# A change to a kernel

A Trainium2 kernel in raw Bass. Each change is traced through the code before it is run; then its result is given, and at the end why.

## The inputs

From the reference program:

~~~python
kernel_name = 'mk_perceiver_d1_seqx_r4_4cc269'
~~~

The reference program's inputs, by name, type and shape:

~~~text
x: float32 [8, 64, 512]
ctx_2048: float32 [8, 1601, 512]
L0_xattn_ln_w: float32 [512]
L0_xattn_ln_b: float32 [512]
L0_xattn_wq: float32 [2048, 512]
L0_xattn_wq_scale: float32 []
L0_xattn_q_in_scale: float32 [512]
L0_xattn_wqx: float32 [2048, 512]
L0_xattn_wqx_scale: float32 []
L0_xattn_qx_in_scale: float32 [512]
L0_xattn_wk: float32 [1024, 512]
L0_xattn_wk_scale: float32 []
L0_xattn_k_in_scale: float32 [512]
L0_xattn_wv: float32 [1024, 512]
L0_xattn_wv_scale: float32 []
L0_xattn_v_in_scale: float32 [512]
L0_xattn_w_kv_x: float32 [2048, 512]
L0_xattn_qln_w: float32 [128]
L0_xattn_qln_b: float32 [128]
L0_xattn_kln_w: float32 [128]
L0_xattn_kln_b: float32 [128]
L0_xattn_qxln_w: float32 [128]
L0_xattn_qxln_b: float32 [128]
L0_xattn_kxln_w: float32 [128]
L0_xattn_kxln_b: float32 [128]
L0_xattn_wproj: float32 [512, 4096]
L0_xattn_proj_w_scale: float32 []
L0_xattn_proj_in_scale: float32 []
L0_xattn_proj_smooth: float32 [4096]
L0_attn_w_qkv: float32 [512, 8192]
L0_attn_w_z: float32 [512, 4096]
L0_attn_w_b: float32 [512, 32]
L0_attn_w_a: float32 [512, 32]
L0_attn_conv_w: float32 [8192, 4]
L0_attn_dt_bias: float32 [32]
L0_attn_a_log: float32 [32]
L0_attn_norm_w: float32 [128]
L0_attn_w_out: float32 [4096, 512]
L0_ffn_gate_w: float32 [8, 512]
L0_ffn_w1: float32 [8, 1024, 512]
L0_ffn_w2: float32 [8, 512, 1024]
L0_ffn_w3: float32 [8, 1024, 512]
~~~

## The kernel

This version passes the check below. Parts that the changes do not touch are left out, as marked.

~~~python
import numpy as np
import concourse.bass as bass
from concourse import mybir
from contextlib import ExitStack
fp32 = mybir.dt.float32
f32r = mybir.dt.float32r
bf16 = mybir.dt.bfloat16
u16 = mybir.dt.uint16
ALU = mybir.AluOpType
ACT = mybir.ActivationFunctionType
AX = mybir.AxisListType
NB, SC, D = 8, 1601, 512
NEG = -1.0e30
VEC = {"ln_w": 0, "ln_b": 4, "s_q": 8, "s_qx": 12, "s_k": 16, "s_v": 20, "qln_w": 24, "qln_b": 25,
       "kln_w": 26, "kln_b": 27, "qxln_w": 28, "qxln_b": 29, "kxln_w": 30, "kxln_b": 31,
       "smooth": 32, "conv": 64, "norm_w": 320}
NVEC = 321
ROW = {"dt_bias": 0, "a_log": 32, "wq": 64, "wqx": 65, "wk": 66, "wv": 67, "pin": 68, "pw": 69}
NROW = 134
KIND = (0, 0, 0, 0, 1, 1, 1, 1, 2, 2, 3, 3)
NBLK = 15
ROWW = 528
TILES = [(128 * i, 128) for i in range(12)] + [(1536, 65)]
SCALE = 1.0 / float(np.sqrt(128.0))
class Steps:
    def __init__(self, sem):
        self.sem, self.n = sem, 0
# ... lines 28 to 33 left out
        self.sem, self.base = sem, base
    def at(self, n):
        return self.sem, self.base + n
def program(nc, x_in, vec_in, row_in, const_in, wattn_in, wk_in, wv_in, ctxt_in, ctxr_in, ctxn_in, wproj_in,
            wqkv_in, wz_in, wba_in, wout_in, gate_in, route_in, spare_in, moe_in, out):
    top = ExitStack()
    with top:
        def sem(name):
            return top.enter_context(nc.semaphore(name))
        def sems(name, n):
            return [sem(f"{name}{i}") for i in range(n)]
        def stack_sb(stack):
            return lambda name, shape, dt=fp32: stack.enter_context(nc.sbuf_tensor(name, shape, dt))
        def dram(name, shape):
            return nc.dram_tensor(name, shape, fp32, kind="Internal").ap()
# ... lines 49 to 60 left out
        ident, ubd = (cst[:, i, :] for i in range(2))
# ... lines 62 to 70 left out
        ps = top.enter_context(nc.psum_tensor("ps", [128, 4096], fp32))
        def bank(i, n=1):
            return ps[:, 512 * i:512 * (i + n)]
        def three(pe, dst, lh, ll, rh, rl, first, last):
            pe.matmul(dst, lh, rh, start=first, stop=False)
            pe.matmul(dst, lh, rl, start=False, stop=False)
            return pe.matmul(dst, ll, rh, start=False, stop=last)
        dv_step, ac_step, pe_step = sem("dv_step"), sem("ac_step"), sem("pe_step")
        vs, cs, ts = Steps(dv_step), Steps(ac_step), Steps(pe_step)
# ... lines 80 to 116 left out
        proj = sem("proj")
        hn_var, hn_rs, hn_nm = sem("hn_var"), sem("hn_rs"), sem("hn_nm")
        hn_ac, hn_dv = sem("hn_ac"), sem("hn_dv")
        turned, heads_out, vv_out = sem("turned"), sem("heads_out"), sem("vv_out")
# ... lines 121 to 356 left out
        sb2 = stack_sb(s2)
# ... lines 358 to 362 left out
        cnh = sb2("cnh", [128, 13, 512], f32r)
        cnl = sb2("cnl", [128, 13, 512], f32r)
        pth = sb2("pth", [128, 13, 128], f32r)
        ptl = sb2("ptl", [128, 13, 128], f32r)
        kf = sb2("kf", [128, 8, SC])
        qb = sb2("qb", [128, 8, 128])
        pr = sb2("pr", [128, 2, SC])
        cnr = pr[:, 1, 0:1024].rearrange("p (a n) -> p a n", a=2)
        pc = sb2("pc", [128, 512])
        xo = sb2("xo", [128, 2, 128])
        kn = pr[:, 0, 0:1024].rearrange("p (g d) -> p g d", g=8)
        kn0 = sb2("kn0", [128, 8, 128])
        sm = sb2("sm", [128, 8])
        mx, nb, rsum, rinv = (sm[:, 2 * k:2 * k + 2] for k in range(4))
        s2.close()
        s12.close()
        d_wv, d_qb = sem("d_wv"), sem("d_qb")
# ... lines 380 to 384 left out
        ct_high, ct_low, cn_high, cn_low = sem("ct_high"), sem("ct_low"), sem("cn_high"), sem("cn_low")
# ... lines 386 to 411 left out
        S = bank(0, 4).rearrange("p (g q t) -> p g q t", g=8, q=4)[:, :, 0:4:3, :]
# ... lines 413 to 468 left out
        def split_ctxt_dv(dv, n):
            w = TILES[n % 13][1]
            dv.wait_ge(ct_high, n + 1)
            dv.tensor_tensor(ctl[:, n % 2, :, 0:w], ctr[:, n % 3, :, 0:w], cth[:, n % 2, :, 0:w].bitcast(fp32),
                             ALU.subtract).then_inc(ct_low, 1)
        def split_ctxt_ac(ac, n):
            w = TILES[n % 13][1]
            ac.wait_ge(d_ct[n % 3], 16 * (n // 3 + 1))
            if n >= 2:
                ac.wait_ge(kx_done, n - 1)
            ac.activation(cth[:, n % 2, :, 0:w], ctr[:, n % 3, :, 0:w], ACT.Copy).then_inc(ct_high, 1)
# ... lines 480 to 517 left out
                    split_ctxt_ac(ac, 1)
        kx_done, kx_var, kx_rs, kx_nm = sem("kx_done"), sem("kx_var"), sem("kx_rs"), sem("kx_nm")
        kn_ac, kn_dv, k_turned, k_out = sem("kn_ac"), sem("kn_dv"), sem("k_turned"), sem("k_out")
        scored, neg_max, p_exp, p_turned = sem("scored"), sem("neg_max"), sem("p_exp"), sem("p_turned")
        p_high, p_low, pv_done, pc_out = sem("p_high"), sem("p_low"), sem("pv_done"), sem("pc_out")
        pc_turned, pcT_out, xo_done, xo_out = sem("pc_turned"), sem("pcT_out"), sem("xo_done"), sem("xo_out")
        KSET = [(0, 2, 6)[(i + 2) % 3] for i in range(13)]
        def ctxn_load(sp, n):
            b, i = divmod(n, 13)
            o, w = TILES[i]
            if n >= 2:
                sp.wait_ge(cn_low, n - 1)
            if b > 0 and i < 2:
                sp.wait_ge(p_turned, 32 * b)
            sp.dma_start(cnr[0:w, n % 2, :], ctxn_in[b, o:o + w, :]).then_inc(d_cn[n % 2], 16)
        def qb_load(sp, b):
            if b > 0:
                sp.wait_ge(scored, 16 * b)
            sp.dma_start(qb[:, :, :].rearrange("p g (h s) -> p g h s", h=2), qx_d[b]).then_inc(d_qb, 16)
        def xo_store(sp, b, g):
            sp.wait_ge(xo_out, 8 * b + g + 1)
            sp.dma_start(cat_d[16 + 2 * g:18 + 2 * g, :, 64 * b:64 * b + 64].rearrange("c p s -> p c s"),
                         xo[:, g % 2, :].rearrange("p (c s) -> p c s", c=2)).then_inc(d_xo[g % 2], 16)
        def s3_sp(sp):
# ... lines 542 to 555 left out
            for b in range(NB):
# ... lines 557 to 569 left out
                for g in range(8):
# ... lines 571 to 584 left out
                    if b == 7 and g == 7:
                        sp.wait_ge(pv_done, 64)
                        pw_load(sp, 2)
                        pw_load(sp, 3)
                    if g > 0:
                        xo_store(sp, b, g - 1)
        def kx_pe(pe, n, parts=(0, 1)):
            b, i = divmod(n, 13)
            w, s = TILES[i][1], n % 2
            if parts[0] == 0:
                pe.wait_ge(ct_low, n + 1)
                if n == 0:
                    pe.wait_ge(wk_low, 4)
                    pe.wait_ge(self_co[1], 4)
                elif i == 0:
                    pe.wait_ge(kn_ac, n)
                    pe.wait_ge(kn_dv, n)
                elif i in (1, 2):
                    if b == 0:
                        pe.wait_ge(self_sub, 4)
                    else:
                        pe.wait_ge(p_exp, 8 * b)
                elif i == 3 and b > 0:
                    pe.wait_ge(xo_out, 8 * b)
                else:
                    pe.wait_ge(kn_ac, n - 2)
                    pe.wait_ge(kn_dv, n - 2)
            for part in parts:
                for c in range(4):
                    f = three(pe, bank(KSET[i] + part)[0:w, :], cth[:, s, c, 0:w], ctl[:, s, c, 0:w],
                              wkh[:, c, 512 * part:512 * part + 512], wkl[:, c, 512 * part:512 * part + 512], c == 0, c == 3)
            if parts[-1] == 1:
                f.then_inc(kx_done, 1)
        def kx_turn_pe(pe, n):
            b, i = divmod(n, 13)
            w = TILES[i][1]
            src = kn if i else kn0
            pe.wait_ge(kn_ac, n + 1)
            pe.wait_ge(kn_dv, n + 1)
            for p in range(2):
                if n == 0:
                    pe.wait_ge(self_co[0], 4)
                elif i == 0:
                    pe.wait_ge(p_low, 32 * b - 1 + p)
                else:
                    pe.wait_ge(k_out, 2 * (n - 1) + p + 1)
                for g in range(4):
                    f = pe.transpose(bank(4 + p)[:, 128 * g:128 * g + w], src[0:w, 4 * p + g, :], ident[0:w, 0:w])
                f.then_inc(k_turned, 1)
        def score_pe(pe, b, g, w):
            m = 8 * b + g
            if w == 0:
                if g == 0:
                    pe.wait_ge(d_qb, 16 * (b + 1))
                    pe.wait_ge(kn_ac, 13 * b + 11)
                    pe.wait_ge(kn_dv, 13 * b + 11)
                else:
                    pe.wait_ge(p_exp, m)
            if w == 2 and g == 0:
                pe.wait_ge(kn_ac, 13 * b + 12)
                pe.wait_ge(kn_dv, 13 * b + 12)
            if g == 0:
                pe.wait_ge(k_out, 2 * (13 * b + min(4 * w + 3, 12)) + 2)
            o, width = 512 * w, min(512, SC - 512 * w)
            f = pe.matmul(ps[:, o:o + width], qb[:, g, :], kf[:, g, o:o + width], start=True, stop=True)
            if w >= 2:
                f.then_inc(scored, 1)
        def p_turn_pe(pe, b, g, parts):
            m, s = 8 * b + g, g % 2
            for w in parts:
                if w == 0:
                    pe.wait_ge(p_exp, m + 1)
                if w >= 2:
                    pe.wait_ge(p_low, 4 * m + w - 1)
                elif g > 0:
                    pe.wait_ge(p_low, 4 * (m - 1) + w + 3)
                else:
                    pe.wait_ge(k_out, 2 * (13 * b + 12) + w + 1)
                for i in range(4 * w, min(4 * w + 4, 13)):
                    o, n = TILES[i]
                    f = pe.transpose(bank(4 + w % 2)[0:n, 128 * (i % 4):128 * (i % 4) + 128], pr[:, s, o:o + n], ident)
                f.then_inc(p_turned, 1)
        def pv_pe(pe, b, g):
            m = 8 * b + g
            if m > 0:
                pe.wait_ge(pc_out, m)
            for i in range(13):
                w = TILES[i][1]
                if g == 0:
                    pe.wait_ge(cn_low, 13 * b + i + 1)
                if i % 4 == 0:
                    pe.wait_ge(p_low, 4 * m + i // 4 + 1)
                f = three(pe, bank(6), pth[0:w, i, :], ptl[0:w, i, :], cnh[0:w, i, :], cnl[0:w, i, :], i == 0, i == 12)
            f.then_inc(pv_done, 1)
        def pc_turn_pe(pe, m):
            pe.wait_ge(pc_out, m + 1)
            if m > 0:
                pe.wait_ge(xo_out, m)
            for c in range(4):
                f = pe.transpose(bank(7)[:, 128 * c:128 * c + 128], pc[:, 128 * c:128 * c + 128], ident)
            f.then_inc(pc_turned, 1)
        def xo_pe(pe, m):
            g = m % 8
            pe.wait_ge(pcT_out, m + 1)
            if m == 0:
                pe.wait_ge(d_wv, 32)
            for c in range(4):
                f = pe.matmul(bank(7)[:, 0:128], wv[:, c, 128 * g:128 * g + 128], pcT[:, c, :], start=c == 0, stop=c == 3)
            f.then_inc(xo_done, 1)
        def s3_pe(pe):
            kx_pe(pe, 0)
            for b in range(NB):
# ... lines 697 to 702 left out
                        xo_pe(pe, 8 * b - 1)
                    if i > 1:
                        kx_turn_pe(pe, n - 2)
                score_pe(pe, b, 0, 0)
                score_pe(pe, b, 0, 1)
                kx_turn_pe(pe, 13 * b + 11)
                score_pe(pe, b, 0, 2)
                kx_turn_pe(pe, 13 * b + 12)
                if b + 1 < NB:
                    kx_pe(pe, 13 * b + 13, (0,))
                score_pe(pe, b, 0, 3)
                if b + 1 < NB:
                    kx_pe(pe, 13 * b + 13, (1,))
                for g in range(8):
                    m = 8 * b + g
                    p_turn_pe(pe, b, g, (0, 1))
                    if g + 1 < 8:
                        for w in range(4):
                            score_pe(pe, b, g + 1, w)
                    p_turn_pe(pe, b, g, (2, 3))
                    if g == 0:
                        last = 13 * b + (14 if b + 1 < NB else 13)
                        pe.wait_ge(kn_ac, last)
                        pe.wait_ge(kn_dv, last)
                    else:
                        pc_turn_pe(pe, m - 1)
                    pv_pe(pe, b, g)
                    if g > 0:
                        xo_pe(pe, m - 1)
        def kx_stats_dv(dv, n):
            b, i = divmod(n, 13)
            w, s = TILES[i][1], i % 4
            src = bank(KSET[i], 2)[0:w, :]
            dv.wait_ge(kx_done, n + 1)
            for g in range(8):
                t = vs(dv.bn_stats(bns[0:w, s, g, :], src[:, 128 * g:128 * g + 128]))
            dv.wait_ge(dv_step, t)
            for g in range(8):
                t = vs(dv.bn_aggr(mv[0:w, s, g, :], bns[0:w, s, g, :]))
            dv.wait_ge(dv_step, t)
            dv.tensor_scalar(nv[0:w, s, :], mv[0:w, s, :, 1], 1e-5, None, ALU.add).then_inc(kx_var, 1)
        def kn_free(eng, n):
            b, i = divmod(n, 13)
            if i == 0 and b > 0:
                eng.wait_ge(k_turned, 2 * (n - 13) + 2)
            elif i == 1 and b > 0:
                eng.wait_ge(k_turned, 2 * (n - 2) + 2)
                eng.wait_ge(p_turned, 32 * b - 4)
            elif i > 1:
                eng.wait_ge(k_turned, 2 * (n - 1) + 2)
        def kx_norm_dv(dv, n):
            b, i = divmod(n, 13)
            w, s = TILES[i][1], i % 4
            src = bank(KSET[i], 2)[0:w, :]
            dst = kn if i else kn0
            dv.wait_ge(kx_rs, n + 1)
            dv.scalar_tensor_tensor(nmr[0:w, s, :], mv[0:w, s, :, 0], -1.0, rs[0:w, s, :],
                                    ALU.mult, ALU.mult).then_inc(kx_nm, 1)
            kn_free(dv, n)
            for g in range(4, 8):
                f = dv.tensor_scalar(dst[0:w, g, :], src[:, 128 * g:128 * g + 128], mv[0:w, s, g, 0:1],
                                     rs[0:w, s, g:g + 1], ALU.subtract, ALU.mult)
            f.then_inc(kn_dv, 1)
        def split_ctxn_dv(dv, n):
            i = n % 13
            w = TILES[i][1]
            dv.wait_ge(cn_high, n + 1)
            dv.tensor_tensor(cnl[0:w, i, :], cnr[0:w, n % 2, :], cnh[0:w, i, :].bitcast(fp32),
                             ALU.subtract).then_inc(cn_low, 1)
        def softmax_dv(dv, b, g):
            m, s = 8 * b + g, g % 2
            dv.wait_ge(scored, 2 * m + 2)
            t = vs(dv.tensor_reduce(mx[:, s:s + 1], ps[:, 0:SC], AX.X, ALU.max))
            dv.wait_ge(dv_step, t)
            dv.tensor_scalar(nb[:, s:s + 1], mx[:, s:s + 1], -SCALE, None, ALU.mult).then_inc(neg_max, 1)
        def rinv_dv(dv, b, g):
            s = g % 2
            dv.wait_ge(p_exp, 8 * b + g + 1)
            return vs(dv.reciprocal(rinv[:, s:s + 1], rsum[:, s:s + 1]))
        def p_low_dv(dv, b, g, parts):
            m = 8 * b + g
            for w in parts:
                n = 65 if w == 3 else 128
                q = min(4, 13 - 4 * w)
                src = bank(4 + w % 2)[0:n, 0:128 * q].rearrange("p (i q) -> p i q", i=q)
                dv.wait_ge(p_high, 4 * m + w + 1)
                dv.tensor_tensor(ptl[0:n, 4 * w:4 * w + q, :], src, pth[0:n, 4 * w:4 * w + q, :].bitcast(fp32),
                                 ALU.subtract).then_inc(p_low, 1)
        def s3_dv(dv):
            kx_stats_dv(dv, 0)
            for c in range(2):
                dv.wait_ge(d_co[c], 64)
            for c in range(4):
                dv.wait_ge(d_qx[c], 64)
            dv.wait_ge(self_o, 8)
            split_ctxt_dv(dv, 2)
            kx_norm_dv(dv, 0)
            for b in range(NB):
                for i in range(1, 13):
                    n = 13 * b + i
                    if i > 1:
                        kx_stats_dv(dv, n - 1)
                    if i > 2:
                        kx_norm_dv(dv, n - 2)
                    split_ctxn_dv(dv, n - 1)
                    if i + 2 < 13 or (i == 11 and b + 1 < NB):
                        split_ctxt_dv(dv, n + 2)
                kx_stats_dv(dv, 13 * b + 12)
                kx_norm_dv(dv, 13 * b + 11)
                kx_norm_dv(dv, 13 * b + 12)
                dv.wait_ge(scored, 16 * b + 1)
                dv.tensor_reduce(mx[:, 0:1], ps[:, 0:1536], AX.X, ALU.max)
                dv.wait_ge(scored, 16 * b + 2)
                t = vs(dv.tensor_reduce(nb[:, 0:1], ps[:, 1536:SC], AX.X, ALU.max))
                dv.wait_ge(dv_step, t)
                t = vs(dv.tensor_tensor(mx[:, 0:1], mx[:, 0:1], nb[:, 0:1], ALU.max))
                dv.wait_ge(dv_step, t)
                dv.tensor_scalar(nb[:, 0:1], mx[:, 0:1], -SCALE, None, ALU.mult).then_inc(neg_max, 1)
                t_rinv = {0: rinv_dv(dv, b, 0)}
                split_ctxn_dv(dv, 13 * b + 12)
                for g in range(8):
                    m = 8 * b + g
                    if g == 0 and b + 1 < NB:
                        kx_stats_dv(dv, 13 * b + 13)
                    p_low_dv(dv, b, g, (0, 1))
                    if g == 0 and b + 1 < NB:
                        kx_norm_dv(dv, 13 * b + 13)
                    if g + 1 < 8:
                        softmax_dv(dv, b, g + 1)
                        t_rinv[g + 1] = rinv_dv(dv, b, g + 1)
                    p_low_dv(dv, b, g, (2, 3))
                    if b == 7:
                        quantize_cat_dv(dv, g)
                    if b == 7 and g == 7:
                        split_proj_dv(dv, 0)
                        split_proj_dv(dv, 1)
                    if g == 7 and b + 1 < NB:
                        split_ctxt_dv(dv, 13 * b + 14)
                        split_ctxt_dv(dv, 13 * b + 15)
                    dv.wait_ge(pv_done, m + 1)
                    dv.wait_ge(dv_step, t_rinv[g])
                    if m > 0:
                        dv.wait_ge(pc_turned, m)
                    dv.tensor_scalar(pc[:, :], bank(6), rinv[:, g % 2:g % 2 + 1], None, ALU.mult).then_inc(pc_out, 1)
        def kx_norm_ac(ac, n):
            b, i = divmod(n, 13)
            w, s = TILES[i][1], i % 4
            src = bank(KSET[i], 2)[0:w, :]
            dst = kn if i else kn0
            ac.wait_ge(kx_nm, n + 1)
            kn_free(ac, n)
            for g in range(4):
                f = ac.activation(dst[0:w, g, :], src[:, 128 * g:128 * g + 128], ACT.Identity,
                                  scale=rs[0:w, s, g:g + 1], bias=nmr[0:w, s, g:g + 1])
            f.then_inc(kn_ac, 1)
        def k_out_ac(ac, n):
            b, i = divmod(n, 13)
            o, w = TILES[i]
            if i == 0 and b > 0:
                ac.wait_ge(scored, 16 * b)
            for p in range(2):
                ac.wait_ge(k_turned, 2 * n + p + 1)
                ac.activation(kf[:, 4 * p:4 * p + 4, o:o + w], bank(4 + p).rearrange("p (g t) -> p g t", g=4)[:, :, 0:w],
                              ACT.Identity, scale=vec[:, 30:31], bias=vec[:, 31:32]).then_inc(k_out, 1)
        def split_ctxn_ac(ac, n):
            b, i = divmod(n, 13)
            w = TILES[i][1]
            ac.wait_ge(d_cn[n % 2], 16 * (n // 2 + 1))
            if i == 0 and b > 0:
                ac.wait_ge(pv_done, 8 * b)
            ac.activation(cnh[0:w, i, :], cnr[0:w, n % 2, :], ACT.Copy).then_inc(cn_high, 1)
        def p_exp_ac(ac, b, g):
            m, s = 8 * b + g, g % 2
            ac.wait_ge(neg_max, m + 1)
            if g == 0:
                ac.wait_ge(k_turned, 2 * (13 * b + 12) + 2)
            elif g == 1:
                ac.wait_ge(cn_low, 13 * b + 13)
            else:
                ac.wait_ge(p_turned, 4 * (m - 2) + 4)
            ac.activation(pr[:, s, :], ps[:, 0:SC], ACT.Exp, scale=SCALE, bias=nb[:, s:s + 1],
                          accum_out=rsum[:, s:s + 1]).then_inc(p_exp, 1)
        def p_high_ac(ac, b, g, parts):
            m = 8 * b + g
            for w in parts:
                n = 65 if w == 3 else 128
                q = min(4, 13 - 4 * w)
                src = bank(4 + w % 2)[0:n, 0:128 * q].rearrange("p (i q) -> p i q", i=q)
                ac.wait_ge(p_turned, 4 * m + w + 1)
                if w == 0 and m > 0:
                    ac.wait_ge(pv_done, m)
                ac.activation(pth[0:n, 4 * w:4 * w + q, :], src, ACT.Copy).then_inc(p_high, 1)
        def pcT_ac(ac, m):
            ac.wait_ge(pc_turned, m + 1)
            if m > 0:
                ac.wait_ge(xo_done, m)
            ac.activation(pcT[:, :, :].rearrange("p c i -> p (c i)"), bank(7), ACT.Copy).then_inc(pcT_out, 1)
        def xo_ac(ac, m):
            s = m % 2
            ac.wait_ge(xo_done, m + 1)
            if m >= 2:
                ac.wait_ge(d_xo[s], 16 * (m // 2))
            ac.activation(xo[:, s, :], bank(7)[:, 0:128], ACT.Copy).then_inc(xo_out, 1)
        def s3_ac(ac):
# ... lines 907 to 913 left out
            for b in range(NB):
# ... lines 915 to 928 left out
                k_out_ac(ac, 13 * b + 11)
                kx_norm_ac(ac, 13 * b + 12)
                k_out_ac(ac, 13 * b + 12)
                p_exp_ac(ac, b, 0)
                split_ctxn_ac(ac, 13 * b + 12)
                for g in range(8):
                    m = 8 * b + g
                    p_high_ac(ac, b, g, (0, 1))
                    if g == 0 and b + 1 < NB:
                        kx_norm_ac(ac, 13 * b + 13)
                    if g + 1 < 8:
                        p_exp_ac(ac, b, g + 1)
                    p_high_ac(ac, b, g, (2, 3))
                    if g > 0:
                        pcT_ac(ac, m - 1)
                    if b == 7:
                        scale_cat_ac(ac, g)
                    if b == 7 and g == 7:
                        split_proj_ac(ac, 0)
                        split_proj_ac(ac, 1)
                    if g == 7 and b + 1 < NB:
                        split_ctxt_ac(ac, 13 * b + 14)
                        split_ctxt_ac(ac, 13 * b + 15)
                    if g > 0:
                        xo_ac(ac, m - 1)
        def s3_po(po):
            po.wait_ge(ln_done, 4)
            for n in range(13 * NB):
                w, s = TILES[n % 13][1], n % 13 % 4
                po.wait_ge(kx_var, n + 1)
                po.tensor_tensor(rs[0:w, s, :], nv[0:w, s, :], half[0:w, 0:8], ALU.pow).then_inc(kx_rs, 1)
# ... lines 960 to 988 left out
        def pw_load(sp, j):
            if j >= 4:
                sp.wait_ge(pw_split, j - 3)
            sp.dma_start(proj_raw(j), wproj_in[4 * j:4 * j + 4].rearrange("c p t -> p c t")).then_inc(d_pw[j % 4].sem, 16)
# ... lines 993 to 1006 left out
        def scale_cat_ac(ac, u):
            ac.wait_ge(d_ca[u % 2], 16 * (u // 2 + 1))
            if u >= 2:
                ac.wait_ge(cat_q, u - 1)
            for c in range(2):
                f = ac.activation(yb3[:, u % 2, c, :], ca[:, u % 2, c, :], ACT.Copy, scale=rsc[:, 16 + 2 * u + c:17 + 2 * u + c])
            f.then_inc(cat_y, 1)
# ... lines 1014 to 1033 left out
        def s4_pe(pe):
            for j in range(8):
                pe.wait_ge(pw_split, j + 1)
                pe.wait_ge(cat_q, 2 * j + 2)
                if j == 0:
                    pe.wait_ge(p_exp, 64)
                for i in range(4):
                    for c in range(4):
                        lhs = cq[:, j % 4, c, 128 * i:128 * i + 128]
# ... lines 1043 to 1087 left out
        def quantize_cat_dv(dv, u):
            yb, j = yb3[:, u % 2, :, :], u // 2
            dv.wait_ge(cat_y, u + 1)
            t = quantize_first(dv, yb, mb3, mb3)
            dv.wait_ge(dv_step, t)
            t = vs(dv.tensor_tensor(yb, yb, mb3[:, :, :], ALU.add))
            dv.wait_ge(dv_step, t)
            if j >= 4:
                dv.wait_ge(pw_used, j - 3)
            dv.tensor_tensor(cq[:, j % 4, 2 * (u % 2):2 * (u % 2) + 2, :], yb, mb3[:, :, :],
                             ALU.subtract).then_inc(cat_q, 1)
# ... lines 1099 to 1185 left out
        qkv_high, qkv_split, qkv_done = sem("qkv_high"), sem("qkv_split"), sem("qkv_done")
# ... lines 1187 to 1195 left out
        kq_done, kqs_out, zeroed = Again(ln_var, 1), Again(ln_rs, 1), Again(ln_done, 4)
        g_masked, b_scaled, decay = Again(x_turned, 4), Again(lnT_done, 4), Again(quant_y, 5)
        aq_out, at_out, sso_out = Again(quant_x, 4), Again(w_high, 12), Again(w_split, 12)
        solved, apA, apB = Again(proj, 48), Again(hn_var, 10), Again(hn_rs, 10)
        apC, apD, apA_out = Again(hn_nm, 10), Again(hn_ac, 10), Again(hn_dv, 10)
        apB_out, apC_out, apD_out = Again(turned, 40), Again(heads_out, 40), Again(vv_out, 8)
        rms_in, rms_out = Again(self_s, 4), Again(self_sub, 4)
        NPOS = 96
        def conv_of(s):
            return s if s < 32 else None if s % 2 == 0 else 32 + (s - 32) // 2
# ... lines 1206 to 1912 left out
        RAW = 6
# ... lines 1914 to 1949 left out
        before = sb8("before", [128, 4, 8])
# ... lines 1951 to 1963 left out
        lgT_out, lg_turned, lg_sub, lg_exp = Again(xo_out, 64), Again(cat_y, 16), Again(cat_q, 16), Again(pw_high, 8)
        sel_out, ranked, pos_out, eb_out = Again(pw_split, 8), Again(attn_out, 4), Again(pw_used, 7), Again(wba_high, 1)
        mo_high, mo_low, mine_out = Again(k_turned, 208), Again(k_out, 208), Again(scored, 128)
        up1_done, up3_done, down_done = Again(neg_max, 64), Again(p_exp, 64), Again(qkv_done, 96)
        h_silu, h_mul, h_turned = Again(p_turned, 256), Again(p_high, 256), Again(p_low, 256)
        h_high, h_low, y_out = Again(pv_done, 64), Again(pc_out, 64), Again(qkv_split, 64)
        xs_turned, xT_high, xT_low, row_kept = Again(tap0, 64), Again(conv_out, 64), Again(silu_out, 64), Again(cv_turned, 64)
        tagged, token_kept, wrow_out = Again(sq_out, 32), Again(sq_sum, 32), Again(vb_out, 32)
        NU = 2 * NBLK
        CHUNKS = [c for u in range(NU + 2) for c in ((u, 0), (u, 1), (u - 2, 2)) if 0 <= c[0] < NU]
        SLOT = {c: q for q, c in enumerate(CHUNKS)}
        def chunk_consumed(eng, q):
            u, k = CHUNKS[q]
            eng.wait_ge(*(up1_done, up3_done, down_done)[k].at(u + 1))
# ... lines 1978 to 2322 left out
_ORDER = ["x", "vec", "row", "const", "wattn", "wk", "wv", "ctxt", "ctxr", "ctxn", "wproj",
          "wqkv", "wz", "wba", "wout", "gate", "route", "spare", "moe"]
def layout(inputs):
    a = {k: np.asarray(v) for k, v in inputs.items()}
    X = {k[9:]: v for k, v in a.items() if k.startswith("L0_xattn_")}
    A = {k[8:]: v for k, v in a.items() if k.startswith("L0_attn_")}
    M = {k[7:]: v for k, v in a.items() if k.startswith("L0_ffn_")}
# ... lines 2330 to 2351 left out
    route = np.concatenate([(k < i), np.ones((128, 128)), np.tile(128.0 * np.arange(4), (128, 1)),
                            np.arange(512).reshape(4, 128).T, np.tile(np.arange(8), (128, 1)),
                            np.tile(np.arange(NBLK), (128, 1))], axis=1).astype(np.float32)
# ... lines 2355 to 2368 left out
def kernel(**inputs):
# ... lines 2370 to 2374 left out
    for name in _ORDER:
        v = np.ascontiguousarray(laid[name])
        arrays["in_" + name] = v
        args.append(nc.dram_tensor("in_" + name, v.shape, mybir.dt.from_np(v.dtype), kind="ExternalInput").ap())
    args.append(nc.dram_tensor("out_0", (512, 512), fp32, kind="ExternalOutput").ap())
# ... lines 2380 to 2383 left out
~~~

## The check

Each version is built for the chip and then run in the instruction-level simulator with its race detector on. The run must end, and the outputs must be finite and agree with the reference within bounds. A version can fail by a data race, a semaphore race, a deadlock, NaN or inf, wrong values, a read of memory that it has not written, or a refusal by the build. The simulator fills memory that was never written with NaN and refuses most reads of bytes that still belong to an earlier tile. The race detector takes semaphore waits and drains, with what follows from them, as order. Queue order serves between TensorE's matmuls and transposes, except in the row-tile case below; on another engine it does not order a compute instruction's write after an earlier compute instruction's read, whatever the distance. It also counts as data races, when nothing orders them, two engines on one PSUM bank and 32-partition quadrant, reads included; two matmuls from different row tiles of one tiling mode into one bank and quadrant; and two Pool instructions in which different Q7 cores both read or both write the same 16 partitions, the cores being counted from each operand's start partition. A wait on an engine's compute instruction covers its earlier compute instructions. Most reads of SBUF or PSUM bytes last written under another tensor's name are refused, padding included.

## Change 1, to the kernel above

~~~diff
--- before.py
+++ after.py
@@ -366,14 +366,15 @@
         ptl = sb2("ptl", [128, 13, 128], f32r)
         kf = sb2("kf", [128, 8, SC])
         qb = sb2("qb", [128, 8, 128])
-        pr = sb2("pr", [128, 2, SC])
-        cnr = pr[:, 1, 0:1024].rearrange("p (a n) -> p a n", a=2)
+        es = sb2("es", [128, 1664])
+        cnr = sb2("cnr", [128, 2, 512])
         pc = sb2("pc", [128, 512])
         xo = sb2("xo", [128, 2, 128])
-        kn = pr[:, 0, 0:1024].rearrange("p (g d) -> p g d", g=8)
+        kn = es[:, 0:1024].rearrange("p (g d) -> p g d", g=8)
         kn0 = sb2("kn0", [128, 8, 128])
-        sm = sb2("sm", [128, 8])
-        mx, nb, rsum, rinv = (sm[:, 2 * k:2 * k + 2] for k in range(4))
+        cm, dg, cs_, one = (sb2(n, [128, 128]) for n in ("cm", "dg", "cs_", "one"))
+        sm = sb2("sm", [128, 4])
+        mx, rinv = (sm[:, 2 * k:2 * k + 2] for k in range(2))
         s2.close()
         s12.close()
         d_wv, d_qb = sem("d_wv"), sem("d_qb")
@@ -518,17 +519,18 @@
                     split_ctxt_ac(ac, 1)
         kx_done, kx_var, kx_rs, kx_nm = sem("kx_done"), sem("kx_var"), sem("kx_rs"), sem("kx_nm")
         kn_ac, kn_dv, k_turned, k_out = sem("kn_ac"), sem("kn_dv"), sem("k_turned"), sem("k_out")
-        scored, neg_max, p_exp, p_turned = sem("scored"), sem("neg_max"), sem("p_exp"), sem("p_turned")
+        scored, col_max, p_exp, max_turned = sem("scored"), sem("col_max"), sem("p_exp"), sem("max_turned")
+        row_max, max_spread, p_sub = Again(hn_var, 10), Again(hn_rs, 10), Again(hn_nm, 10)
+        p_used, p_summed, row_summed = Again(hn_ac, 10), Again(hn_dv, 10), Again(turned, 40)
         p_high, p_low, pv_done, pc_out = sem("p_high"), sem("p_low"), sem("pv_done"), sem("pc_out")
         pc_turned, pcT_out, xo_done, xo_out = sem("pc_turned"), sem("pcT_out"), sem("xo_done"), sem("xo_out")
+        turn_ps, spread_ps, sum_ps = bank(4)[:, 0:128], bank(4)[:, 128:256], bank(4)[:, 256:257]
         KSET = [(0, 2, 6)[(i + 2) % 3] for i in range(13)]
         def ctxn_load(sp, n):
             b, i = divmod(n, 13)
             o, w = TILES[i]
             if n >= 2:
                 sp.wait_ge(cn_low, n - 1)
-            if b > 0 and i < 2:
-                sp.wait_ge(p_turned, 32 * b)
             sp.dma_start(cnr[0:w, n % 2, :], ctxn_in[b, o:o + w, :]).then_inc(d_cn[n % 2], 16)
         def qb_load(sp, b):
             if b > 0:
@@ -588,10 +590,10 @@
                         pw_load(sp, 3)
                     if g > 0:
                         xo_store(sp, b, g - 1)
-        def kx_pe(pe, n, parts=(0, 1)):
+        def kx_pe(pe, n, parts=(0, 1), chunks=(0, 1, 2, 3)):
             b, i = divmod(n, 13)
             w, s = TILES[i][1], n % 2
-            if parts[0] == 0:
+            if parts[0] == 0 and chunks[0] == 0:
                 pe.wait_ge(ct_low, n + 1)
                 if n == 0:
                     pe.wait_ge(wk_low, 4)
@@ -602,18 +604,20 @@
                 elif i in (1, 2):
                     if b == 0:
                         pe.wait_ge(self_sub, 4)
+                    elif i == 1:
+                        pe.wait_ge(*p_sub.at(32 * b))
                     else:
-                        pe.wait_ge(p_exp, 8 * b)
+                        pe.wait_ge(pc_out, 8 * b)
                 elif i == 3 and b > 0:
                     pe.wait_ge(xo_out, 8 * b)
                 else:
                     pe.wait_ge(kn_ac, n - 2)
                     pe.wait_ge(kn_dv, n - 2)
             for part in parts:
-                for c in range(4):
+                for c in chunks:
                     f = three(pe, bank(KSET[i] + part)[0:w, :], cth[:, s, c, 0:w], ctl[:, s, c, 0:w],
                               wkh[:, c, 512 * part:512 * part + 512], wkl[:, c, 512 * part:512 * part + 512], c == 0, c == 3)
-            if parts[-1] == 1:
+            if parts[-1] == 1 and chunks[-1] == 3:
                 f.then_inc(kx_done, 1)
         def kx_turn_pe(pe, n):
             b, i = divmod(n, 13)
@@ -625,57 +629,76 @@
                 if n == 0:
                     pe.wait_ge(self_co[0], 4)
                 elif i == 0:
-                    pe.wait_ge(p_low, 32 * b - 1 + p)
+                    pe.wait_ge(pc_out, 8 * b)
                 else:
                     pe.wait_ge(k_out, 2 * (n - 1) + p + 1)
                 for g in range(4):
                     f = pe.transpose(bank(4 + p)[:, 128 * g:128 * g + w], src[0:w, 4 * p + g, :], ident[0:w, 0:w])
                 f.then_inc(k_turned, 1)
-        def score_pe(pe, b, g, w):
+        def score_pe(pe, b, g, tiles):
             m = 8 * b + g
-            if w == 0:
+            for i in tiles:
+                o, w = TILES[i]
                 if g == 0:
-                    pe.wait_ge(d_qb, 16 * (b + 1))
-                    pe.wait_ge(kn_ac, 13 * b + 11)
-                    pe.wait_ge(kn_dv, 13 * b + 11)
-                else:
-                    pe.wait_ge(p_exp, m)
-            if w == 2 and g == 0:
-                pe.wait_ge(kn_ac, 13 * b + 12)
-                pe.wait_ge(kn_dv, 13 * b + 12)
-            if g == 0:
-                pe.wait_ge(k_out, 2 * (13 * b + min(4 * w + 3, 12)) + 2)
-            o, width = 512 * w, min(512, SC - 512 * w)
-            f = pe.matmul(ps[:, o:o + width], qb[:, g, :], kf[:, g, o:o + width], start=True, stop=True)
-            if w >= 2:
-                f.then_inc(scored, 1)
-        def p_turn_pe(pe, b, g, parts):
-            m, s = 8 * b + g, g % 2
-            for w in parts:
-                if w == 0:
-                    pe.wait_ge(p_exp, m + 1)
-                if w >= 2:
-                    pe.wait_ge(p_low, 4 * m + w - 1)
-                elif g > 0:
-                    pe.wait_ge(p_low, 4 * (m - 1) + w + 3)
-                else:
-                    pe.wait_ge(k_out, 2 * (13 * b + 12) + w + 1)
-                for i in range(4 * w, min(4 * w + 4, 13)):
-                    o, n = TILES[i]
-                    f = pe.transpose(bank(4 + w % 2)[0:n, 128 * (i % 4):128 * (i % 4) + 128], pr[:, s, o:o + n], ident)
-                f.then_inc(p_turned, 1)
+                    if i == 0:
+                        pe.wait_ge(d_qb, 16 * (b + 1))
+                        pe.wait_ge(kn_ac, 13 * b + 11)
+                        pe.wait_ge(kn_dv, 13 * b + 11)
+                    elif i == 8:
+                        pe.wait_ge(kn_ac, 13 * b + 12)
+                        pe.wait_ge(kn_dv, 13 * b + 12)
+                    pe.wait_ge(k_out, 2 * (13 * b + i) + 2)
+                elif i % 4 == 0:
+                    pe.wait_ge(*p_sub.at(4 * (m - 1) + i // 4 + 1))
+                f = pe.matmul(ps[0:w, o:o + 128], kf[:, g, o:o + w], qb[:, g, :], start=True, stop=True)
+                if i >= 11:
+                    f.then_inc(scored, 1)
+        def max_turn_pe(pe, m):
+            pe.wait_ge(col_max, m + 1)
+            pe.transpose(turn_ps, cm[:, :], ident).then_inc(max_turned, 1)
+        def max_spread_pe(pe, m):
+            pe.wait_ge(*row_max.at(m + 1))
+            if m > 0:
+                pe.wait_ge(*p_sub.at(4 * m))
+            pe.matmul(spread_ps, one[:, :], dg[:, :], start=True, stop=True).then_inc(max_spread.sem, 1)
+        def row_sum_pe(pe, m):
+            pe.wait_ge(*p_summed.at(m + 1))
+            if m > 0:
+                pe.wait_ge(pc_out, m)
+            pe.matmul(sum_ps, cs_[:, :], one[:, 0:1], start=True, stop=True).then_inc(row_summed.sem, 1)
         def pv_pe(pe, b, g):
             m = 8 * b + g
             if m > 0:
                 pe.wait_ge(pc_out, m)
+            if g == 0:
+                pe.wait_ge(k_out, 2 * (13 * b + 12) + 2)
+            early, late = (3, 5) if g > 0 else (8, 10)
             for i in range(13):
                 w = TILES[i][1]
                 if g == 0:
                     pe.wait_ge(cn_low, 13 * b + i + 1)
                 if i % 4 == 0:
                     pe.wait_ge(p_low, 4 * m + i // 4 + 1)
-                f = three(pe, bank(6), pth[0:w, i, :], ptl[0:w, i, :], cnh[0:w, i, :], cnl[0:w, i, :], i == 0, i == 12)
-            f.then_inc(pv_done, 1)
+                f = three(pe, bank(5), pth[0:w, i, :], ptl[0:w, i, :], cnh[0:w, i, :], cnl[0:w, i, :], i == 0, i == 12)
+                if i == 12:
+                    f.then_inc(pv_done, 1)
+                elif i % 4 == 3:
+                    f.then_inc(p_used.sem, 1)
+                if i == early:
+                    row_sum_pe(pe, m)
+                    if g + 1 < 8:
+                        max_turn_pe(pe, m + 1)
+                    if g == 1:
+                        last = 13 * b + (14 if b + 1 < NB else 13)
+                        pe.wait_ge(kn_ac, last)
+                        pe.wait_ge(kn_dv, last)
+                    if g > 0:
+                        pc_turn_pe(pe, m - 1)
+                if i == late:
+                    if g + 1 < 8:
+                        max_spread_pe(pe, m + 1)
+                    if g > 0:
+                        xo_pe(pe, m - 1)
         def pc_turn_pe(pe, m):
             pe.wait_ge(pc_out, m + 1)
             if m > 0:
@@ -703,32 +726,25 @@
                         xo_pe(pe, 8 * b - 1)
                     if i > 1:
                         kx_turn_pe(pe, n - 2)
-                score_pe(pe, b, 0, 0)
-                score_pe(pe, b, 0, 1)
+                score_pe(pe, b, 0, range(0, 8))
                 kx_turn_pe(pe, 13 * b + 11)
-                score_pe(pe, b, 0, 2)
+                score_pe(pe, b, 0, range(8, 12))
                 kx_turn_pe(pe, 13 * b + 12)
                 if b + 1 < NB:
-                    kx_pe(pe, 13 * b + 13, (0,))
-                score_pe(pe, b, 0, 3)
+                    kx_pe(pe, 13 * b + 13, (0,), (0, 1))
+                score_pe(pe, b, 0, (12,))
                 if b + 1 < NB:
-                    kx_pe(pe, 13 * b + 13, (1,))
+                    kx_pe(pe, 13 * b + 13, (0,), (2, 3))
+                max_turn_pe(pe, 8 * b)
+                if b + 1 < NB:
+                    kx_pe(pe, 13 * b + 13, (1,), (0, 1))
+                max_spread_pe(pe, 8 * b)
+                if b + 1 < NB:
+                    kx_pe(pe, 13 * b + 13, (1,), (2, 3))
                 for g in range(8):
-                    m = 8 * b + g
-                    p_turn_pe(pe, b, g, (0, 1))
                     if g + 1 < 8:
-                        for w in range(4):
-                            score_pe(pe, b, g + 1, w)
-                    p_turn_pe(pe, b, g, (2, 3))
-                    if g == 0:
-                        last = 13 * b + (14 if b + 1 < NB else 13)
-                        pe.wait_ge(kn_ac, last)
-                        pe.wait_ge(kn_dv, last)
-                    else:
-                        pc_turn_pe(pe, m - 1)
+                        score_pe(pe, b, g + 1, range(13))
                     pv_pe(pe, b, g)
-                    if g > 0:
-                        xo_pe(pe, m - 1)
         def kx_stats_dv(dv, n):
             b, i = divmod(n, 13)
             w, s = TILES[i][1], i % 4
@@ -747,7 +763,8 @@
                 eng.wait_ge(k_turned, 2 * (n - 13) + 2)
             elif i == 1 and b > 0:
                 eng.wait_ge(k_turned, 2 * (n - 2) + 2)
-                eng.wait_ge(p_turned, 32 * b - 4)
+                eng.wait_ge(p_low, 32 * b)
+                eng.wait_ge(*p_summed.at(8 * b))
             elif i > 1:
                 eng.wait_ge(k_turned, 2 * (n - 1) + 2)
         def kx_norm_dv(dv, n):
@@ -769,25 +786,56 @@
             dv.wait_ge(cn_high, n + 1)
             dv.tensor_tensor(cnl[0:w, i, :], cnr[0:w, n % 2, :], cnh[0:w, i, :].bitcast(fp32),
                              ALU.subtract).then_inc(cn_low, 1)
-        def softmax_dv(dv, b, g):
-            m, s = 8 * b + g, g % 2
+        def piece(a, p, n=128):
+            q = min(4, 13 - 4 * p)
+            return a[0:n, 512 * p:512 * p + 128 * q].rearrange("p (i q) -> p i q", i=q)
+        def col_max_dv(dv, m):
+            dv.wait_ge(scored, 2 * m + 1)
+            t = vs(dv.tensor_reduce(cm[:, :], ps[:, 0:1536].rearrange("p (i q) -> p q i", i=12), AX.X, ALU.max))
             dv.wait_ge(scored, 2 * m + 2)
-            t = vs(dv.tensor_reduce(mx[:, s:s + 1], ps[:, 0:SC], AX.X, ALU.max))
-            dv.wait_ge(dv_step, t)
-            dv.tensor_scalar(nb[:, s:s + 1], mx[:, s:s + 1], -SCALE, None, ALU.mult).then_inc(neg_max, 1)
-        def rinv_dv(dv, b, g):
-            s = g % 2
-            dv.wait_ge(p_exp, 8 * b + g + 1)
-            return vs(dv.reciprocal(rinv[:, s:s + 1], rsum[:, s:s + 1]))
-        def p_low_dv(dv, b, g, parts):
-            m = 8 * b + g
-            for w in parts:
-                n = 65 if w == 3 else 128
-                q = min(4, 13 - 4 * w)
-                src = bank(4 + w % 2)[0:n, 0:128 * q].rearrange("p (i q) -> p i q", i=q)
-                dv.wait_ge(p_high, 4 * m + w + 1)
-                dv.tensor_tensor(ptl[0:n, 4 * w:4 * w + q, :], src, pth[0:n, 4 * w:4 * w + q, :].bitcast(fp32),
+            dv.wait_ge(dv_step, t)
+            dv.tensor_tensor(cm[0:65, :], cm[0:65, :], ps[0:65, 1536:1664], ALU.max).then_inc(col_max, 1)
+        def row_max_dv(dv, m):
+            s = m % 2
+            dv.wait_ge(max_turned, m + 1)
+            t = vs(dv.tensor_reduce(mx[:, s:s + 1], turn_ps, AX.X, ALU.max))
+            t_rinv = rinv_dv(dv, m - 1) if m % 8 else None
+            dv.wait_ge(dv_step, t)
+            dv.tensor_scalar(dg[:, :], ident, mx[:, s:s + 1], None, ALU.mult).then_inc(row_max.sem, 1)
+            return t_rinv
+        def p_sub_dv(dv, m):
+            dv.wait_ge(*max_spread.at(m + 1))
+            t = vs(dv.tensor_copy(cm[:, :], spread_ps))
+            if m % 8 == 0:
+                dv.wait_ge(k_turned, 2 * (13 * (m // 8) + 12) + 2)
+            else:
+                dv.wait_ge(p_low, 4 * m)
+                dv.wait_ge(*p_summed.at(m))
+            dv.wait_ge(dv_step, t)
+            for p in range(4):
+                n = 65 if p == 3 else 128
+                q = 1 if p == 3 else 4
+                dv.tensor_tensor(piece(es, p, n), piece(ps, p, n), cm[0:n, :].unsqueeze(1).to_broadcast([n, q, 128]),
+                                 ALU.subtract).then_inc(p_sub.sem, 1)
+        def p_sum_dv(dv, m):
+            dv.wait_ge(p_exp, 4 * m + 4)
+            dv.tensor_reduce(cs_[:, :], es[:, :].rearrange("p (i q) -> p q i", i=13), AX.X, ALU.add).then_inc(p_summed.sem, 1)
+        def rinv_dv(dv, m):
+            dv.wait_ge(*row_summed.at(m + 1))
+            return vs(dv.reciprocal(rinv[:, m % 2:m % 2 + 1], sum_ps))
+        def p_low_dv(dv, m, parts):
+            for p in parts:
+                n = 65 if p == 3 else 128
+                q = min(4, 13 - 4 * p)
+                dv.wait_ge(p_high, 4 * m + p + 1)
+                dv.tensor_tensor(ptl[0:n, 4 * p:4 * p + q, :], piece(es, p, n), pth[0:n, 4 * p:4 * p + q, :].bitcast(fp32),
                                  ALU.subtract).then_inc(p_low, 1)
+        def pc_dv(dv, m, t_rinv):
+            dv.wait_ge(pv_done, m + 1)
+            dv.wait_ge(dv_step, t_rinv)
+            if m > 0:
+                dv.wait_ge(pc_turned, m)
+            dv.tensor_scalar(pc[:, :], bank(5), rinv[:, m % 2:m % 2 + 1], None, ALU.mult).then_inc(pc_out, 1)
         def s3_dv(dv):
             kx_stats_dv(dv, 0)
             for c in range(2):
@@ -795,6 +843,8 @@
             for c in range(4):
                 dv.wait_ge(d_qx[c], 64)
             dv.wait_ge(self_o, 8)
+            vs(dv.memset(one[:, :], 1.0))
+            vs(dv.memset(es[64:128, 1536:1664], 0.0))
             split_ctxt_dv(dv, 2)
             kx_norm_dv(dv, 0)
             for b in range(NB):
@@ -810,27 +860,24 @@
                 kx_stats_dv(dv, 13 * b + 12)
                 kx_norm_dv(dv, 13 * b + 11)
                 kx_norm_dv(dv, 13 * b + 12)
-                dv.wait_ge(scored, 16 * b + 1)
-                dv.tensor_reduce(mx[:, 0:1], ps[:, 0:1536], AX.X, ALU.max)
-                dv.wait_ge(scored, 16 * b + 2)
-                t = vs(dv.tensor_reduce(nb[:, 0:1], ps[:, 1536:SC], AX.X, ALU.max))
-                dv.wait_ge(dv_step, t)
-                t = vs(dv.tensor_tensor(mx[:, 0:1], mx[:, 0:1], nb[:, 0:1], ALU.max))
-                dv.wait_ge(dv_step, t)
-                dv.tensor_scalar(nb[:, 0:1], mx[:, 0:1], -SCALE, None, ALU.mult).then_inc(neg_max, 1)
-                t_rinv = {0: rinv_dv(dv, b, 0)}
+                col_max_dv(dv, 8 * b)
                 split_ctxn_dv(dv, 13 * b + 12)
+                row_max_dv(dv, 8 * b)
+                p_sub_dv(dv, 8 * b)
+                p_low_dv(dv, 8 * b, range(4))
+                p_sum_dv(dv, 8 * b)
                 for g in range(8):
                     m = 8 * b + g
-                    if g == 0 and b + 1 < NB:
-                        kx_stats_dv(dv, 13 * b + 13)
-                    p_low_dv(dv, b, g, (0, 1))
+                    if g + 1 < 8:
+                        col_max_dv(dv, m + 1)
+                        t_rinv = row_max_dv(dv, m + 1)
+                        if g == 0 and b + 1 < NB:
+                            kx_stats_dv(dv, 13 * b + 13)
+                        p_sub_dv(dv, m + 1)
                     if g == 0 and b + 1 < NB:
                         kx_norm_dv(dv, 13 * b + 13)
-                    if g + 1 < 8:
-                        softmax_dv(dv, b, g + 1)
-                        t_rinv[g + 1] = rinv_dv(dv, b, g + 1)
-                    p_low_dv(dv, b, g, (2, 3))
+                    if g == 7:
+                        t_rinv = rinv_dv(dv, m)
                     if b == 7:
                         quantize_cat_dv(dv, g)
                     if b == 7 and g == 7:
@@ -839,11 +886,13 @@
                     if g == 7 and b + 1 < NB:
                         split_ctxt_dv(dv, 13 * b + 14)
                         split_ctxt_dv(dv, 13 * b + 15)
-                    dv.wait_ge(pv_done, m + 1)
-                    dv.wait_ge(dv_step, t_rinv[g])
-                    if m > 0:
-                        dv.wait_ge(pc_turned, m)
-                    dv.tensor_scalar(pc[:, :], bank(6), rinv[:, g % 2:g % 2 + 1], None, ALU.mult).then_inc(pc_out, 1)
+                    if g + 1 < 8:
+                        p_low_dv(dv, m + 1, range(2))
+                        p_sum_dv(dv, m + 1)
+                        p_low_dv(dv, m + 1, (2,))
+                    pc_dv(dv, m, t_rinv)
+                    if g + 1 < 8:
+                        p_low_dv(dv, m + 1, (3,))
         def kx_norm_ac(ac, n):
             b, i = divmod(n, 13)
             w, s = TILES[i][1], i % 4
@@ -871,27 +920,20 @@
             if i == 0 and b > 0:
                 ac.wait_ge(pv_done, 8 * b)
             ac.activation(cnh[0:w, i, :], cnr[0:w, n % 2, :], ACT.Copy).then_inc(cn_high, 1)
-        def p_exp_ac(ac, b, g):
-            m, s = 8 * b + g, g % 2
-            ac.wait_ge(neg_max, m + 1)
-            if g == 0:
-                ac.wait_ge(k_turned, 2 * (13 * b + 12) + 2)
-            elif g == 1:
-                ac.wait_ge(cn_low, 13 * b + 13)
-            else:
-                ac.wait_ge(p_turned, 4 * (m - 2) + 4)
-            ac.activation(pr[:, s, :], ps[:, 0:SC], ACT.Exp, scale=SCALE, bias=nb[:, s:s + 1],
-                          accum_out=rsum[:, s:s + 1]).then_inc(p_exp, 1)
-        def p_high_ac(ac, b, g, parts):
-            m = 8 * b + g
-            for w in parts:
-                n = 65 if w == 3 else 128
-                q = min(4, 13 - 4 * w)
-                src = bank(4 + w % 2)[0:n, 0:128 * q].rearrange("p (i q) -> p i q", i=q)
-                ac.wait_ge(p_turned, 4 * m + w + 1)
-                if w == 0 and m > 0:
+        def p_exp_ac(ac, m, p):
+            n = 65 if p == 3 else 128
+            ac.wait_ge(*p_sub.at(4 * m + p + 1))
+            ac.activation(piece(es, p, n), piece(es, p, n), ACT.Exp, scale=SCALE).then_inc(p_exp, 1)
+        def p_high_ac(ac, m, p):
+            n = 65 if p == 3 else 128
+            q = min(4, 13 - 4 * p)
+            ac.wait_ge(p_exp, 4 * m + p + 1)
+            if m > 0:
+                if p < 3:
+                    ac.wait_ge(*p_used.at(3 * (m - 1) + p + 1))
+                else:
                     ac.wait_ge(pv_done, m)
-                ac.activation(pth[0:n, 4 * w:4 * w + q, :], src, ACT.Copy).then_inc(p_high, 1)
+            ac.activation(pth[0:n, 4 * p:4 * p + q, :], piece(es, p, n), ACT.Copy).then_inc(p_high, 1)
         def pcT_ac(ac, m):
             ac.wait_ge(pc_turned, m + 1)
             if m > 0:
@@ -929,18 +971,29 @@
                 k_out_ac(ac, 13 * b + 11)
                 kx_norm_ac(ac, 13 * b + 12)
                 k_out_ac(ac, 13 * b + 12)
-                p_exp_ac(ac, b, 0)
                 split_ctxn_ac(ac, 13 * b + 12)
+                m = 8 * b
+                p_exp_ac(ac, m, 0)
+                for p in range(3):
+                    p_exp_ac(ac, m, p + 1)
+                    p_high_ac(ac, m, p)
+                p_high_ac(ac, m, 3)
+                if b + 1 < NB:
+                    kx_norm_ac(ac, 13 * b + 13)
                 for g in range(8):
                     m = 8 * b + g
-                    p_high_ac(ac, b, g, (0, 1))
-                    if g == 0 and b + 1 < NB:
-                        kx_norm_ac(ac, 13 * b + 13)
-                    if g + 1 < 8:
-                        p_exp_ac(ac, b, g + 1)
-                    p_high_ac(ac, b, g, (2, 3))
                     if g > 0:
                         pcT_ac(ac, m - 1)
+                    if g + 1 < 8:
+                        p_exp_ac(ac, m + 1, 0)
+                    if g > 0:
+                        xo_ac(ac, m - 1)
+                    if g + 1 < 8:
+                        p_exp_ac(ac, m + 1, 1)
+                        p_high_ac(ac, m + 1, 0)
+                        p_exp_ac(ac, m + 1, 2)
+                        p_exp_ac(ac, m + 1, 3)
+                        p_high_ac(ac, m + 1, 1)
                     if b == 7:
                         scale_cat_ac(ac, g)
                     if b == 7 and g == 7:
@@ -949,8 +1002,9 @@
                     if g == 7 and b + 1 < NB:
                         split_ctxt_ac(ac, 13 * b + 14)
                         split_ctxt_ac(ac, 13 * b + 15)
-                    if g > 0:
-                        xo_ac(ac, m - 1)
+                    if g + 1 < 8:
+                        p_high_ac(ac, m + 1, 2)
+                        p_high_ac(ac, m + 1, 3)
         def s3_po(po):
             po.wait_ge(ln_done, 4)
             for n in range(13 * NB):
@@ -1036,7 +1090,7 @@
                 pe.wait_ge(pw_split, j + 1)
                 pe.wait_ge(cat_q, 2 * j + 2)
                 if j == 0:
-                    pe.wait_ge(p_exp, 64)
+                    pe.wait_ge(*p_sub.at(256))
                 for i in range(4):
                     for c in range(4):
                         lhs = cq[:, j % 4, c, 128 * i:128 * i + 128]
@@ -1196,9 +1250,9 @@
         kq_done, kqs_out, zeroed = Again(ln_var, 1), Again(ln_rs, 1), Again(ln_done, 4)
         g_masked, b_scaled, decay = Again(x_turned, 4), Again(lnT_done, 4), Again(quant_y, 5)
         aq_out, at_out, sso_out = Again(quant_x, 4), Again(w_high, 12), Again(w_split, 12)
-        solved, apA, apB = Again(proj, 48), Again(hn_var, 10), Again(hn_rs, 10)
-        apC, apD, apA_out = Again(hn_nm, 10), Again(hn_ac, 10), Again(hn_dv, 10)
-        apB_out, apC_out, apD_out = Again(turned, 40), Again(heads_out, 40), Again(vv_out, 8)
+        solved, apA, apB = Again(proj, 48), Again(hn_var, 74), Again(hn_rs, 74)
+        apC, apD, apA_out = Again(hn_nm, 266), Again(hn_ac, 202), Again(hn_dv, 74)
+        apB_out, apC_out, apD_out = Again(turned, 104), Again(heads_out, 40), Again(vv_out, 8)
         rms_in, rms_out = Again(self_s, 4), Again(self_sub, 4)
         NPOS = 96
         def conv_of(s):
@@ -1964,8 +2018,8 @@
         lgT_out, lg_turned, lg_sub, lg_exp = Again(xo_out, 64), Again(cat_y, 16), Again(cat_q, 16), Again(pw_high, 8)
         sel_out, ranked, pos_out, eb_out = Again(pw_split, 8), Again(attn_out, 4), Again(pw_used, 7), Again(wba_high, 1)
         mo_high, mo_low, mine_out = Again(k_turned, 208), Again(k_out, 208), Again(scored, 128)
-        up1_done, up3_done, down_done = Again(neg_max, 64), Again(p_exp, 64), Again(qkv_done, 96)
-        h_silu, h_mul, h_turned = Again(p_turned, 256), Again(p_high, 256), Again(p_low, 256)
+        up1_done, up3_done, down_done = Again(col_max, 64), Again(p_exp, 256), Again(qkv_done, 96)
+        h_silu, h_mul, h_turned = Again(max_turned, 64), Again(p_high, 256), Again(p_low, 256)
         h_high, h_low, y_out = Again(pv_done, 64), Again(pc_out, 64), Again(qkv_split, 64)
         xs_turned, xT_high, xT_low, row_kept = Again(tap0, 64), Again(conv_out, 64), Again(silu_out, 64), Again(cv_turned, 64)
         tagged, token_kept, wrow_out = Again(sq_out, 32), Again(sq_sum, 32), Again(vb_out, 32)
~~~

### Trace

1. Hunks in order.
 - Allocation: `pr` goes; `es` [128,1664], its own `cnr`, `cm`, `dg`, `cs_`, `one` and a smaller `sm` come.
 - Semaphores: `col_max` and `max_turned` replace `neg_max` and `p_turned`; six `Again` views of the `hn_*`/`turned` semaphores. Bank 4 gets `turn_ps`, `spread_ps`, `sum_ps`.
 - `ctxn_load` loses its `p_turned` wait. `kx_pe` gains `chunks` and new bank waits. `kx_turn_pe` i=0 waits `pc_out`.
 - Scores come out transposed (keys on partitions). `max_turn_pe`, `max_spread_pe`, `row_sum_pe` are new. PV moves from bank 6 to 5.
 - DV: `col_max_dv`, `row_max_dv`, `p_sub_dv`, `p_sum_dv`, `pc_dv`, two memsets. ACT: exp in four pieces, in place.
 - Tail: `s4_pe` waits `p_sub.at(256)`; later `Again` bases move.

2. Space. Old `pr` 12808 B plus `sm` 32 is 12840. New: `es` 6656, `cnr` 4096, four of 512 B = 2048, `sm` 16, giving 12816. It shrinks by 24 B. Two semaphores out, two in.

3. Arithmetic. Score tile i is `ps[0:w, o:o+128]`, o up to 1536, so banks 0 to 3. `cm[k,q]` is the max over 12 tiles, then over rows 0:65 of tile 12. Its transpose, reduced, gives `mx[q]`; `dg` is diag(mx); `one`ᵀ·`dg` puts mx[q] on every partition. Subtraction, then exp with SCALE. `cs_`ᵀ·`one[:,0:1]` gives the sum on partition q, matching `pc`'s rows. PV takes `pth[0:w,i,:]` as [key, query]. The values agree with softmax.

4. Does `p_sum_dv` read unwritten bytes? It reads all 1664 columns. Columns 0:1536 are written on 128 rows by `p_sub`; 1536:1664 on rows 0:65 by piece 3, and 65:128 by `memset(es[64:128,1536:1664], 0.0)`. `kn` is a view of `es` in columns 0:1024, so it never spoils the zeros. The memset precedes `p_sub` on DV, and `p_exp` waited on `p_sub`, so the read is ordered. Likewise `one` precedes `row_max`, on which PE waits.

5. Semaphore totals. row_max: 64 on 10 = 74. max_spread: 74. p_sub: 4·64+10 = 266. p_used: 3·64+10 = 202. p_summed 74. row_summed 40+64 = 104. The later bases read 74, 74, 266, 202, 74, 104. col_max 64, max_turned 64, p_exp 256, scored 128, p_high and p_low 256: all match. Increments begin only after the long DV/PE/ACT chain of stage 3, past the old uses that are printed.

6. `cm` on DV: can `col_max_dv(m+1)` overwrite it while piece 3 of `p_sub_dv(m)` reads? `scored` 2(m+1)+1 comes from tile 11, and PE had waited only for `p_sub` 4m+3 by then, so this path leaves piece 3 open. But DV ran `p_sum_dv(m)` first, which waits `p_exp` 4m+4, and that exp waited `p_sub` 4m+4. The order exists. The copy from `spread_ps` into `cm` waits `max_spread` m+1, a PE instruction later than the transpose that reads `cm`; RAW inside `p_sub_dv` is closed by `dv_step`.

7. Other small buffers. `dg`: rewritten in `row_max_dv(m+1)` after DV waited `max_spread` m+1. `cs_`: `p_sum_dv(m+1)` comes after `rinv_dv(m)`, which waits `row_summed` m+1; at g=7 the explicit `rinv_dv(dv, m)` does it. `rinv` slot: `row_sum_pe(m)` waited `pc_out` m, so the use at m−2 is over. `mx` alternates and passes through PE each time.

8. Bank 4 collisions. Sequence in pv(m): row_sum(m), max_turn(m+1), DV reads turn and sum, max_spread(m+1), DV copies. row_sum(m) waits `p_summed` m+1, which covers the copy of m. DV reads `turn_ps` only after `max_turned`, with row_sum already past on PE. max_spread waits `row_max`, incremented by the instruction behind both `tensor_reduce` and `rinv_dv`. At batch start the transposes of tile 12 are drained: `score_pe` tile 12 waits `k_out` 2(13b+12)+2 before `max_turn_pe`. At batch end `kx_turn_pe` i=0 waits `pc_out` 8b, after rinv and the bank 5 read.

9. Banks 0 to 3, 5, 6, 7. KSET gives tile 10 bank 0, 11 bank 2, 12 bank 6, next tile 0 bank 6. Tiles 0..7 of scores wait kn 13b+11, 8..12 wait 13b+12. Score of m+1, tile 4p, waits `p_sub` 4m+p+1, the last reader of bank p; `col_max` of m is earlier on DV. i=1 waits p_sub 32b. Bank 5: pv waits `pc_out` m. Bank 7: pc_turn starts only at g=1 after kn 13b+14, so the norm of the next batch's first tile is done; i=3 waits `xo_out` 8b. The kx group split in chunks stays open in bank 6 while PE starts groups in banks 3 and 4; the Trainium skill's PSUM page says `first_mm` clears bits only in its own bank, so the sum survives.

10. `es` reuse. `p_sub_dv(m)` waits `p_low` 4m (hence all p_high) and `p_summed` m; at g=0 `k_turned` 26b+26, with the older readers covered by `kn_free` i=1: `p_low` 32b and `p_summed` 8b, waited on both engines. `pth`: piece p waits `p_used` 3(m−1)+p+1, increments at i=3, 7, 11, and piece 3 waits `pv_done` m. `ptl` follows through `p_high`.

11. Deadlock, g=0 of batch b. ACT sits at `kx_norm_ac(13b+13)` until DV's kx_norm, behind p_sub(8b+1), behind max_spread(8b+1) in pv(8b) after i=10. pv(8b) needs p_low 4·8b+3 by then, and ACT issued all four p_high before the norm, DV all four p_low. It moves. Middle trip, m=4: pv(4) i=3 raises p_used 13; row_sum needs pc_out 4, from the preceding DV trip; max_turn needs col_max 6, from scores issued before pv; pc_turn(3) needs xo_out 3, ACT's trip before; max_spread needs row_max 6; xo_pe(3) needs pcT_out 4, first on ACT. Then p_sub(5), exp(5,0..3), high(5,0..3) against p_used 13..15 and pv_done 5. Clear.

12. Last batch, b=7, g<7: `scale_cat_ac` follows p_high(m+1,1), needing only i=7 of pv(m) (at g=0 i=10, through max_spread), so `quantize_cat_dv` ahead of `p_low_dv(m+1)` cannot block. At g=7 no m+1 work is issued; `rinv_dv(63)` waits row_summed 104, whose PE side needs p_summed 74, done at g=6. SP waits pv_done 64 before the store of m=62; `xo_ac(62)` needs only stores to m=60.

13. `cnr` without the p_turned wait: it has its own bytes and `cn_low` n−1 closes slot n%2. First loads and the memsets on stage-2 bytes: DV has passed `kx_done` 1 (PE after self_co[1] 4), `d_co`, `d_qx` and `self_o`. The SP waits in lines 542 to 555, and where the projection buffers of batch 7 lie against the shifted `es`, `cm` and `pc`, are not printed.

14. New operands: DV and ACT only on PSUM, fp32; M=65 outputs start at partition 0; the 1-column matmul is fp32 within one bank; the strided reduce is an ordinary free-dimension pattern. `bias` is left out of the Exp; other builder behaviour is not visible here.

15. Weighing. No fault followed from the printed lines. The riskiest new access is the overwrite of `cm` in `col_max_dv(m+1)`, closed by `dv.wait_ge(p_exp, 4 * m + 4)`. The remainder of the risk is in unprinted overlays. The forecast is a pass.

Verdict before the run: it passes the check (chance of passing: 78 in 100).

### Result

The version passed the check. It also gave the right result on a Trainium2 chip.

## Why change 1 passed

A near version failed with a data race:

~~~text
PsumBankConflict: PSUM bank conflict (core 0): DVE READ(ps) and the earlier PE WRITE(ps) both use PSUM bank 3, partitions 0-31, and nothing orders them: the earlier instruction is PE instruction #1217 and engine DVE is only synchronized with PE instructions through #1216.
Prior Instruction I-19364 :  PE Matmult wait:S[hn_dv]>=11 out=[dt.float32@ps_set+1920:[[4096, 128], [1, 1]]] in=[dt.float32@one_set:[[128, 128], [1, 1]], dt.float32@cs__set:[[128, 128], [1, 128]]] start_tensor_calc=True stop_tensor_calc=True tile_size=(128, 128) tile_position=(0, 0)  update:S[turned]++1
[cut]
~~~

From that version to this one (the hunks that bear on the fault; 3 others are left out):

~~~diff
--- before.py
+++ after.py
@@ -525,5 +525,5 @@
         p_high, p_low, pv_done, pc_out = sem("p_high"), sem("p_low"), sem("pv_done"), sem("pc_out")
         pc_turned, pcT_out, xo_done, xo_out = sem("pc_turned"), sem("pcT_out"), sem("xo_done"), sem("xo_out")
-        turn_ps, spread_ps, sum_ps = ps[:, 1664:1792], ps[:, 1792:1920], ps[:, 1920:1921]
+        turn_ps, spread_ps, sum_ps = bank(4)[:, 0:128], bank(4)[:, 128:256], bank(4)[:, 256:257]
         KSET = [(0, 2, 6)[(i + 2) % 3] for i in range(13)]
         def ctxn_load(sp, n):
@@ -686,4 +686,5 @@
                     f.then_inc(p_used.sem, 1)
                 if i == early:
+                    row_sum_pe(pe, m)
                     if g + 1 < 8:
                         max_turn_pe(pe, m + 1)
@@ -694,5 +695,4 @@
                     if g > 0:
                         pc_turn_pe(pe, m - 1)
-                    row_sum_pe(pe, m)
                 if i == late:
                     if g + 1 < 8:
@@ -800,6 +800,8 @@
             dv.wait_ge(max_turned, m + 1)
             t = vs(dv.tensor_reduce(mx[:, s:s + 1], turn_ps, AX.X, ALU.max))
+            t_rinv = rinv_dv(dv, m - 1) if m % 8 else None
             dv.wait_ge(dv_step, t)
             dv.tensor_scalar(dg[:, :], ident, mx[:, s:s + 1], None, ALU.mult).then_inc(row_max.sem, 1)
+            return t_rinv
         def p_sub_dv(dv, m):
             dv.wait_ge(*max_spread.at(m + 1))
@@ -869,5 +871,5 @@
                     if g + 1 < 8:
                         col_max_dv(dv, m + 1)
-                        row_max_dv(dv, m + 1)
+                        t_rinv = row_max_dv(dv, m + 1)
                         if g == 0 and b + 1 < NB:
                             kx_stats_dv(dv, 13 * b + 13)
@@ -875,5 +877,6 @@
                     if g == 0 and b + 1 < NB:
                         kx_norm_dv(dv, 13 * b + 13)
-                    t_rinv = rinv_dv(dv, m)
+                    if g == 7:
+                        t_rinv = rinv_dv(dv, m)
                     if b == 7:
                         quantize_cat_dv(dv, g)
~~~

The easiest place to break is the bank that `turn_ps`, `spread_ps` and `sum_ps` share, used by both PE and DVE. The check counts two engines on one bank and quadrant as a conflict unless ordered, whatever the columns.

In the near version these sat in bank 3 (offset 1920 is `sum_ps`), and `row_sum_pe(pe, m)` came after `max_turn_pe(pe, m + 1)`. The message's PE matmul waits `hn_dv` >= 11, which is `p_summed.at(1)`, so it is the row sum of m = 0. DVE was synchronized only through #1216, one instruction earlier, likely `max_turn_pe(pe, 1)`. The DVE read is likely the `tensor_reduce` of `turn_ps` in `row_max_dv`; the message does not name it.

Here `row_sum_pe(pe, m)` is issued first at `i == early`. A wait on an engine's compute instruction covers its earlier compute instructions, so `dv.wait_ge(max_turned, m + 1)` now covers the row sum too. The return direction also holds: `rinv_dv(dv, m - 1)` reads `sum_ps` before the `row_max` increment that `max_spread_pe` waits for. At g = 7 the separate `rinv_dv` is followed by `pc_dv`, and the next batch's `kx_turn_pe` waits `pc_out` 8b. The move to bank 4 alone would not order the pair, since all three views still share a bank (not run).

The trace in hindsight. The forecast was right. Step 8 decided it: "with row_sum already past on PE" is exactly the order the near version lacked, and it also names the `row_max` increment behind `rinv_dv`.

Step 9 is false where it says the kx group "stays open in bank 6 while PE starts groups in banks 3 and 4". Only score tile 12 (bank 3) falls inside the bank 6 group, which chunks (2, 3) close before `max_turn_pe`. The group open during `max_spread_pe` is part 1, in bank 7. The conclusion stands, as the banks still differ.

Step 15 ranked `cm` as riskiest; the near run points to the shared bank. Step 13 left unprinted SP waits and the projection overlays open; the pass settles those for the check, and the chip result was right.

To carry over. When small PSUM results used by two engines are packed into one bank, check for each read that its wait covers the latest earlier write to any part of that bank, not only the write of the columns read.
